# A change to a kernel

A Trainium2 kernel in Tile. Each change is traced through the code before it is run; then its result is given, and at the end why.

## The inputs

The reference program's inputs, by name, type and shape:

~~~text
x: float32 [1, 256, 64, 64]
L0_conv_Wq: float32 [256, 256]
L0_conv_Wk: float32 [256, 256]
L0_conv_Wv: float32 [256, 256]
L0_conv_Wout: float32 [256, 768]
L0_conv_bout: float32 [256]
L1_conv_w_in: float32 [256, 256]
L1_conv_b_in: float32 [256]
L1_conv_dw_w: float32 [256, 1, 3, 3]
L1_conv_dw_b: float32 [256]
L1_conv_ln_g: float32 [256]
L1_conv_ln_b: float32 [256]
L1_conv_w_off: float32 [256, 144]
L1_conv_b_off: float32 [144]
L1_conv_w_mask: float32 [256, 72]
L1_conv_b_mask: float32 [72]
L1_conv_w_out: float32 [256, 256]
L1_conv_b_out: float32 [256]
L1_conv_bn_g: float32 [256]
L1_conv_bn_b: float32 [256]
L1_conv_bn_mean: float32 [256]
L1_conv_bn_var: float32 [256]
L2_attn_wq_w: float32 [256, 256]
L2_attn_wq_b: float32 [256]
L2_attn_wk_w: float32 [256, 256]
L2_attn_wk_b: float32 [256]
L2_attn_wv_w: float32 [256, 256]
L2_attn_wv_b: float32 [256]
L2_attn_wo_w: float32 [256, 256]
L2_attn_wo_b: float32 [256]
L2_attn_wg_w: float32 [1, 1024]
L2_attn_wg_b: float32 [1]
L2_attn_kv_norm_scale: float32 [1, 8, 1, 32, 32]
L2_attn_qk_norm_scale: float32 [1, 8, 1]
L2_ffn_router_w: float32 [8, 256]
L2_ffn_w1: float32 [8, 256, 256]
L2_ffn_b1: float32 [8, 256]
L2_ffn_w2: float32 [8, 256, 256]
L2_ffn_b2: float32 [8, 256]
L3_attn_Wq: float32 [256, 256]
L3_attn_bq: float32 [256]
L3_attn_Wk: float32 [256, 256]
L3_attn_bk: float32 [256]
L3_attn_Wv: float32 [256, 256]
L3_attn_bv: float32 [256]
L3_ffn_Wg: float32 [256, 8]
L3_ffn_bg: float32 [8]
L3_ffn_W1: float32 [8, 256, 1024]
L3_ffn_b1: float32 [8, 1024]
L3_ffn_W2: float32 [8, 1024, 256]
L3_ffn_b2: float32 [8, 256]
~~~

## The kernel

This version passes the check below. Parts that the changes do not touch are left out, as marked.

~~~python
from contextlib import ExitStack
import numpy as np
import concourse.bass as bass
import concourse.tile as tile
from concourse import mybir
from concourse.ap import dram_disjoint_views
from concourse.masks import make_identity
F32 = mybir.dt.float32
BF16 = mybir.dt.bfloat16
I32 = mybir.dt.int32
AF = mybir.ActivationFunctionType
ALU = mybir.AluOpType
AX = mybir.AxisListType
PSUM = bass.MemoryType.PSUM
DRAM = bass.MemoryType.DRAM
P = 128
C = 256
HW = 64
N = HW * HW
NT = N // P
NB = 512
NBLK = N // NB
TPB = NB // P
NH = 8
D = C // NH
NE = 8
# ... lines 27 to 29 left out
HH = HW // 2
# ... lines 31 to 33 left out
TR, TCOL = 8, 16
HC = TCOL // 2
NU = HW // HC
# ... lines 37 to 39 left out
MT = 2 * P
NTILE = 2 * N // MT + NE - 1
MOST = NTILE - 3
NI = MT // P
CX = C + 4
LAG = 2
PP = {}
# ... lines 47 to 53 stand in the diff
NPP = _at
PR = {}
_at = 0
for _name, _n in [
    ("b_omp", 3 * GP), ("b_in", C),
    ("b_qkv2", 3 * C), ("qk_scale", NH), ("wg_b", 1), ("wo_b", C),
    ("bv3", C), ("bg3", NE),
    ("ln_g", C), ("ln_b", C), ("b_om", 3 * GP),
]:
    PR[_name] = slice(_at, _at + _n)
    _at += _n
NPR = _at
def bc(ap, axis, n):
    ap = ap.unsqueeze(axis)
    shape = list(ap.shape)
    shape[axis] = n
    return ap.to_broadcast(shape)
class Net:
    def __init__(self, tc, A):
        self.tc, self.nc, self.A = tc, tc.nc, A
        self.w = {}
        self.r = {}
    def constants(self, pool):
        nc = self.nc
        self.ident = pool.tile([P, P], F32, tag="ident", name="ident")
        make_identity(nc, self.ident)
        self.ones_row = pool.tile([1, P], F32, tag="ones_row", name="ones_row")
        nc.gpsimd.memset(self.ones_row, 1.0)
# ... lines 82 to 87 stand in the diff
        nc.gpsimd.memset(self.grp, 0.125)
        nc.gpsimd.affine_select(out=self.grp, in_=self.grp, pattern=[[-8, 16], [0, 8]], base=0,
                                channel_multiplier=1, compare_op=ALU.is_ge, fill=0.0)
        nc.gpsimd.affine_select(out=self.grp, in_=self.grp, pattern=[[8, 16], [0, 8]], base=7,
                                channel_multiplier=-1, compare_op=ALU.is_ge, fill=0.0)
# ... lines 93 to 101 left out
    def rows(self, pool, first, last):
        lo, hi = PR[first].start, PR[last].stop
        pr = pool.tile([P, hi - lo], F32, tag=f"pr_{first}", name="pr", bufs=1)
        self.nc.scalar.dma_start(out=pr, in_=self.A["pr"][lo:hi].partition_broadcast(P))
        for name, at in PR.items():
            if lo <= at.start and at.stop <= hi:
                self.r[name] = pr[:, at.start - lo : at.stop - lo]
    def par(self, name, i=0, n=1):
        at = PP[name].start + i
        return self.pp[:, at : at + n]
    def row(self, name):
        return self.r[name]
    def mm(self, out, pairs):
        for i, (lhsT, rhs) in enumerate(pairs):
            self.nc.tensor.matmul(out, lhsT, rhs, start=(i == 0), stop=(i == len(pairs) - 1))
# ... lines 117 to 123 left out
    def group_norm(self, x, dst):
        nc, tc = self.nc, self.tc
        with tc.tile_pool(name="gn", bufs=1) as pool:
            mv = pool.tile([P, 2, 2], F32, tag="mv", name="gn_mv")
# ... lines 128 to 140 left out
        with tc.tile_pool(name="gn_ps", bufs=1, space=PSUM) as ps:
# ... lines 142 to 153 left out
    def layer_norm(self, pool, x, out, eps, on_act=False):
        stats, root, scales, apply = self.norm_parts(pool, x, out, eps, on_act)
        stats(range(x.shape[1]))
        root()
        r, shift = scales()
        apply()
        return r, shift
    def norm_parts(self, pool, x, out, eps, on_act):
# ... lines 162 to 164 left out
        room = lambda nm, *more: pool.tile([P, TPB] + list(more), F32, tag=nm, name=nm)[:, :n]
        st, mv = room("ln_st", 6), room("ln_mv", 2)
        got = {}
        def stats(tiles):
            for i in tiles:
                nc.vector.bn_stats(st[:, i, :], x[:, i, :])
# ... lines 171 to 178 stand in the diff
            shift = got["shift"] = room("ln_shift") if on_act else None
            if on_act:
                nc.vector.scalar_tensor_tensor(shift, mv[:, :, 0], -1.0, r, ALU.mult, ALU.mult)
            return r, shift
        def apply():
            r, shift = got["r"], got["shift"]
            for i in range(n):
                if on_act:
                    nc.scalar.activation(to(i), x[:, i, :], AF.Identity, bias=shift[:, i : i + 1], scale=r[:, i : i + 1])
                else:
                    nc.vector.tensor_scalar(to(i), x[:, i, :], mv[:, i, 0:1], r[:, i : i + 1], ALU.subtract, ALU.mult)
        return stats, root, scales, apply
    def to_channels(self, ps_pool, tag, src, dst, *more, on_act=False):
        nc = self.nc
        for k in range(2):
            ps = ps_pool.tile([P, NB], F32, tag=tag, name="tr_ps")
            for i in range(TPB):
                for z, a in enumerate((src,) + more):
                    nc.tensor.matmul(ps[:, i * P : (i + 1) * P], a[:, i, k * P : (k + 1) * P], self.ident, is_transpose=True,
                                     start=(i == 0 and z == 0), stop=(i == TPB - 1 and z == len(more)))
            if k == 0 or on_act:
                nc.scalar.copy(dst[:, k, :], ps)
            else:
                nc.vector.tensor_copy(dst[:, k, :], ps)
    def consts0(self, pool):
# ... lines 204 to 209 left out
        self.gate = pool.tile([P, TR, HW + 1], F32, tag="gate", name="gate")
        nc.gpsimd.memset(self.gate, 1.0)
        nc.gpsimd.memset(self.gate[:, :, 0:1], 0.0)
    def masks0(self, pool, tmp):
# ... lines 214 to 245 left out
            at = tmp.tile([P, 10 * TR], F32, tag="at", name="m_at", bufs=2)[:, : n * w].rearrange("p (n w) -> p n w", n=n)
# ... lines 247 to 250 left out
        for ws, nr, n in ((32, 2, 10), (16, 1, 14)):
            rows = tmp.tile([P, 3, TR], F32, tag=f"rows{ws}", name="m_rows")
            cols = tmp.tile([P, 5, TCOL], F32, tag=f"cols{ws}", name="m_cols")
# ... lines 254 to 278 left out
        for ws, n, rows, halves in made:
# ... lines 280 to 284 left out
        for to, of in ((0, 0), (6, 4)):
            nc.gpsimd.tensor_copy(M[16][:, :, to : to + 2], bc(M[32][:, 1, of : of + 2], 1, 3))
        return M
    def layer0(self, xc, x, xd, done):
        nc, tc = self.nc, self.tc
        mom = self.mom
        with tc.tile_pool(name="l0", bufs=1) as pool, tc.tile_pool(name="l0d", bufs=1, space=DRAM) as dpool:
# ... lines 292 to 304 left out
            ):
# ... lines 306 to 309 left out
                with tc.tile_pool(name="l0m", bufs=1) as tmp, tc.manual_schedule(engines={ET.DVE, ET.Pool, ET.Activation}):
                    root = tmp.tile([P, 1], F32, tag="root", name="m_root")
# ... lines 312 to 314 left out
                    T = tpool.tile([P, HW + 1, HW + 1], F32, tag="T", name="l0_T")
# ... lines 316 to 367 left out
    def channels0(self, hf, y, dst, nb, base, ps, also=None):
        nc = self.nc
        blk = slice(nb * NB, (nb + 1) * NB)
        p = ps.tile([P, NB], F32, tag="qk", name="l0_qk_ps", bufs=3)
        cols = slice(base + hf * P, base + hf * P + P)
# ... lines 373 to 380 left out
        rows = T[:, 1:].rearrange("p (i r) x -> p i r x", r=TR)
        add = lambda o, a: nc.vector.tensor_tensor(o, o, a, ALU.add)
# ... lines 383 to 386 left out
        for go in rest:
# ... lines 388 to 400 left out
            kt4 = wp.tile([P, TPB, P], F32, tag="kt", name="l0_kt")
            ss = wp.tile([P, TPB, 4], F32, tag="ss", name="l0_ss")
            sq = wp.tile([P, TPB, 4, D], F32, tag="sq", name="l0_sq", bufs=1)
# ... lines 404 to 418 left out
        def values(nb, kt4, ss, ps_v):
            ts = slice(nb * TPB, (nb + 1) * TPB)
            vb = wp.tile([P, TPB, P], F32, tag="vb", name="l0_vb") if v is None else v[:, ts, :]
            nc.vector.reciprocal(ss, ss)
            for i, p in zip(range(0, TPB, 2), ps_v):
                vs = vb[:, i : i + 2, :].rearrange("p t (h c) -> p t h c", c=D)
                nc.vector.tensor_mul(vs, p, bc(ss[:, i : i + 2], 3, D))
            nc.sync.dma_start(out=vd[ts].rearrange("t p c -> p t c"), in_=vb)
            return kt4, vb
        def tiles(nb, kt4, vb):
            sums = [ps.tile([P, TPB, D], F32, tag="qk", name="l0_S_ps", bufs=3) for _ in range(2)]
            for i in range(TPB):
                for h in range(4):
                    for b, p in enumerate(sums):
                        half, hp = slice(b * HW, (b + 1) * HW), slice(h * D, (h + 1) * D)
                        self.mm(p[hp, i, :], [(kt4[half, i, hp], vb[half, i, hp])])
            for b, p in enumerate(sums):
                nc.scalar.copy(S[:, nb, b::2, :], p)
# ... lines 437 to 475 left out
        for go in behind:
# ... lines 477 to 489 left out
            pairs = pool.tile([P, NBLK, 4, D], F32, tag="pairs", name="l0_pairs")
# ... lines 491 to 502 left out
            def rows():
                ends, two = S[:, 0:8:7], S[:, 1:7:5]
                plus(ends, R[:, 0:5:4], R[:, 1:6:4])
                plus(two, R[:, 2:7:4], R[:, 3:8:4])
                plus(ends, ends, two)
                for i in range(1, 4):
                    plus(S[:, i], S[:, i - 1], R[:, i + 3])
                    plus(S[:, 7 - i], S[:, 8 - i], R[:, 4 - i])
                nc.sync.dma_start(out=fard[hf], in_=S)
# ... lines 512 to 558 left out
        for I in range(NBLK):
# ... lines 560 to 617 left out
    def region0(self, full, jobs, wp, ps, after, before=None):
# ... lines 619 to 622 left out
        heads = [(pair, j, slice((2 * pair + j) * D, (2 * pair + j + 1) * D)) for j in range(2) for pair in range(2)]
# ... lines 624 to 694 left out
        def scale():
            nc.vector.tensor_mul(o[:, 0, :], o[:, 0, :], rcp[0])
            if hf == 0:
                self.clear_list(I, o[:, 0, :], wp)
        cols = slice(I * NB, (I + 1) * NB)
# ... lines 700 to 708 left out
        def project(m):
            def go():
                p = ps.tile([P, NB], F32, tag="cx", name="l0_x_ps")
                self.mm(p, [(w["w_out0"][:, wi * 2 + hf, m * P : (m + 1) * P], o[:, wi, :]) for wi in range(3)])
                pv = p.rearrange("p (u r c) -> p u r c", u=NU, r=TR)
                xv = xs[:, m, :].rearrange("p (r u c) -> p u r c", r=TR, u=NU)
                nc.vector.tensor_add(xv, xv, pv)
                if hf == 1:
                    nc.vector.bn_stats(st[m][:, I, :], xs[:, m, :])
                if m == 1:
                    nc.sync.dma_start(out=xd.rearrange("m p n -> p m n")[:, :, cols], in_=xs)
            return go
# ... lines 721 to 732 left out
        with tc.tile_pool(name="l1", bufs=1) as pool:
# ... lines 734 to 767 left out
        for at in (0, VW - 2):
# ... lines 769 to 771 left out
        def values(b):
            vs = wp.tile([P, TPB, C], F32, tag="vs", name="l1_v", bufs=2)
            for i in range(0, TPB, 2):
                p = ps.tile([P, 2, C], F32, tag="acc", name="l1_v_ps", bufs=2)
                for j in range(2):
                    r = b * TPB + i + j
                    for kt in range(2):
                        for h in range(2):
                            nc.tensor.matmul(p[h * HW : (h + 1) * HW, j, :], y[:, kt, h, r + 1, 1 : HW + 1],
                                             w["w_in1"][:, kt, :], start=(kt == 0), stop=(kt == 1))
                nc.vector.tensor_add(vs[:, i : i + 2, :], p, bc(self.row("b_in"), 1, 2))
            for h in range(2):
                r0 = HH * h + b * TPB + 2
                nc.sync.dma_start(out=vt[2 : HW + 2, r0 : r0 + TPB, :], in_=vs[h * HW : (h + 1) * HW])
# ... lines 786 to 796 left out
        with self.tc.manual_schedule(engines={mybir.EngineType.PE}):
# ... lines 798 to 840 left out
        mv = wp.tile([P, R, 2], F32, tag="mv", name="l1_mv")
# ... lines 842 to 855 left out
        def norm():
            for r in range(R):
                nc.vector.bn_stats(st[:, r, :], f[r // 2][:, r % 2, :])
                nc.vector.bn_aggr(mv[:, r, :], st[:, r, :])
            rs = self.rstd(wp, mv[:, :, 1], 1e-5, "l1_rstd")
            for i in range(2):
                n.append(wp.tile([P, 2, C], F32, tag="n", name="l1_n"))
                for j in range(2):
                    r = 2 * i + j
                    nc.vector.tensor_scalar(n[i][:, j, :], f[i][:, j, :], mv[:, r, 0:1], rs[:, r : r + 1], ALU.subtract, ALU.mult)
        def turn(i):
            fT.append(wp.tile([P, 2, 2, P], F32, tag="fT", name="fT"))
            p = ps.tile([P, 2, 2, P], F32, tag="c", name="l1_c_ps")
            for j in range(2):
                for kt in range(2):
                    nc.tensor.transpose(p[:, kt, j, :], n[i][:, j, kt * P : (kt + 1) * P], self.ident)
            for kt in range(2):
                nc.scalar.activation(fT[i][:, kt], p[:, kt], AF.Gelu, bias=self.par("ln_b", kt), scale=self.par("ln_g", kt))
        def project(i):
            p = ps.tile([P, 2, 3 * GP], F32, tag="m", name="om_ps")
            for j in range(2):
                self.mm(p[:, j, :], [(fT[i][:, kt, j, :], w["w_om1p"][:, kt, :]) for kt in range(2)])
            nc.vector.tensor_add(om[:, 2 * i : 2 * i + 2, :], p, bc(self.row("b_omp"), 1, 2))
        call = lambda g, *a: lambda: g(*a)
# ... lines 880 to 908 left out
        def across():
            nc.gpsimd.tensor_tensor(ax, hx, bc(om[:, :, 2 * GP :], 2, 3), ALU.mult)
        def columns(kx):
            ks = slice(kx * K3, (kx + 1) * K3)
            tmp = wp.tile([P, R, 2, 3, K3], F32, tag="tmp", name="l1_tmp", bufs=1) if kx else None
# ... lines 914 to 920 left out
        def rows(dy):
            ts = [term(dy - ky, ky) for ky in range(3) if 0 <= dy - ky < 3]
            if len(ts) == 1:
                nc.gpsimd.tensor_copy(wg[:, :, dy], ts[0])
            else:
                nc.gpsimd.tensor_tensor(wg[:, :, dy], ts[0], ts[1], ALU.add)
            if len(ts) == 3:
                nc.gpsimd.tensor_tensor(wg[:, :, dy], wg[:, :, dy], ts[2], ALU.add)
        call = lambda g, *a: lambda: g(*a)
# ... lines 930 to 935 left out
        held = {}
# ... lines 937 to 959 left out
                pr = wp.tile([P, 5, NH, D], F32, tag="pr", name="l1_pr", bufs=3)
# ... lines 961 to 972 left out
        def project(i, aT, m):
            o = ps.tile([P, 2, 2, HW], F32, tag="o", name="l1_o_ps")
            self.mm(o.rearrange("p j h x -> p (j h x)"), [(w["w_out1"][:, kt, m * P : (m + 1) * P], aT[:, kt, :]) for kt in range(2)])
            sl = wp.tile([P, 2, 2, HW], F32, tag="sl", name="sl")
            nc.scalar.activation(sl, o, AF.Silu, bias=bn_t[:, m : m + 1], scale=bn_s[:, m : m + 1])
            xs = sx[:, m, :, 2 * i : 2 * i + 2].rearrange("p h r x -> p r h x")
            nc.vector.tensor_add(xs, xs, sl)
# ... lines 980 to 986 left out
        call = lambda g, *a: lambda: g(*a)
# ... lines 988 to 1013 left out
                        ps = ps_t.tile([P, 2, C], F32, tag="ps", name="pt_ps")
# ... lines 1015 to 1029 left out
        with tc.tile_pool(name="l1a_tok", bufs=4, space=PSUM) as ps:
# ... lines 1031 to 1091 left out
                at = wp.tile([P, T4, GP], F32, tag="at", name="at")
# ... lines 1093 to 1156 left out
    def attn2(self, t, S):
        nc, tc = self.nc, self.tc
        with tc.tile_pool(name="a2", bufs=1) as pool:
            A = {}
            A["qk"] = pool.tile([P, NT, 2 * C], F32, tag="qk", name="a2_qk")
            A["v"] = pool.tile([P, NT, C], F32, tag="v", name="a2_v")
            A["vT"] = pool.tile([P, 2, N], F32, tag="vT", name="a2_vT")
            for nm in ("sim", "gate", "fac"):
                A[nm] = pool.tile([P, 2, NT // 2, NH], F32, tag=nm, name=f"a2_{nm}")
            tri = self.triangle(pool)
            wg_bd = pool.tile([P, 2, P], F32, tag="wg_bd", name="wg_bd")
            self.kv_blocks(pool, None, wg_bd)
            ked = pool.tile([P, 2, D], F32, tag="ked", name="a2_ked")
            nc.sync.dma_start(out=ked, in_=self.A["kvn_ed"].rearrange("(m p d) -> p m d", p=P, d=D))
# ... lines 1171 to 1194 stand in the diff
            with (
                left,
                tc.tile_pool(name="a2x", bufs=2) as wp,
                tc.tile_pool(name="a2x_ps", bufs=1, space=PSUM) as ps,
            ):
                bank = lambda few=False: ps.tile([P, TPB * NE if few else NB], F32, tag="few" if few else "r", name="f_r_ps")
                def route(t0, T):
                    n = A["qk"][:, t0 : t0 + T, :].rearrange("p t c -> p (t c)")[:, : T * CX]
                    nT = A["v"][:, t0 : t0 + T, :].rearrange("p t c -> p (t c)").rearrange("p (a n) -> p a n", a=2)
                    return self.route_parts(t0, T, t, S, wp, n.rearrange("p (i c) -> p i c", c=CX), nT, bank)
# ... lines 1205 to 1211 left out
    def kv_blocks(self, pool, kv_bd, wg_bd):
        nc, A = self.nc, self.A
# ... lines 1214 to 1221 left out
        for h in range(4):
            hp = slice(h * D, (h + 1) * D)
            if kv_bd is not None:
                nc.vector.tensor_copy(kv_bd[hp, :, hp], kvd[hp])
            nc.vector.tensor_mul(wg_bd[hp, :, hp], kvd[hp], bc(wg[hp], 1, 2))
    def triangle(self, pool):
        nc = self.nc
        tri = pool.tile([P, P], F32, tag="tri", name="tri", bufs=1)
        nc.gpsimd.memset(tri, 1.0)
# ... lines 1231 to 1298 stand in the diff
        def product(ti):
            if ti % 8 == 0:
                banks.append(ps.tile([P, 8, 2, D], F32, tag=f"st{ti // 8}", name="a2_st_ps"))
            for m in range(2):
                for h in range(4):
                    hp, at = slice(h * D, (h + 1) * D), slice(m * P + h * D, m * P + (h + 1) * D)
                    nc.tensor.matmul(banks[-1][hp, ti % 8, m, :], A["v"][:, ti, at], A["qk"][:, ti, C + at.start : C + at.stop], start=True, stop=True)
            if ti % 4 == 3 or ti == NT - 2:
                lo = ti // 4 * 4
                nc.scalar.copy(st[:, lo + 1 : ti + 2], banks[-1][:, lo % 8 : ti % 8 + 1])
# ... lines 1309 to 1311 left out
    def attn2_fac(self, A):
        nc, tc = self.nc, self.tc
        ET = mybir.EngineType
        NS, L = NT // 2, 2 * P
# ... lines 1316 to 1319 left out
        ):
            states = self.attn2_states(A, ps)
            def beside(n):
                for go in states[:n]:
                    go()
                del states[:n]
# ... lines 1326 to 1328 left out
            nc.vector.tensor_reduce(seg, self.ident.rearrange("p (s h) -> p s h", h=NH), AX.X, ALU.add)
            nc.vector.tensor_reduce(hot, self.ident.rearrange("p (s h) -> p h s", h=NH), AX.X, ALU.add)
            nc.gpsimd.tensor_copy(hotT.rearrange("p (s h) -> p s h", h=NH), bc(self.ident[:NH, :NH], 1, NS))
            rows = ps.tile([P, 2, 2, P], F32, tag="rows", name="a2_rows")
            for j, nm in enumerate(("gate", "sim")):
                for a in range(2):
                    nc.tensor.transpose(rows[:, j, a, :], A[nm][:, a].rearrange("p s h -> p (s h)"), self.ident)
# ... lines 1336 to 1348 stand in the diff
                for j, f in enumerate(first):
# ... lines 1350 to 1357 stand in the diff
                nc.vector.tensor_reduce(out, z, AX.X, ALU.add)
                return out
            ends = pool.tile([P, 4], F32, tag="ends", name="a2_ends")
            nc.vector.tensor_reduce(ends[:, 0:1], g, AX.X, ALU.add)
            nc.vector.tensor_reduce(ends[:, 1:2], s, AX.X, ALU.max)
# ... lines 1363 to 1366 left out
            c2 = carry([ends[:, 0:1], ends[:, 1:2]], sums_and_tops, (0.0, -3e38), 8)
            mx = pool.tile([P, L + 1], F32, tag="mx", name="a2_mx")
            nc.vector.tensor_copy(mx[:, 0:1], c2[:, 1:2])
            nc.vector.tensor_tensor_scan(mx[:, 1:], s, s, c2[:, 1:2], ALU.max, ALU.max)
            far = pool.tile([P, L], F32, tag="far", name="a2_far")
            nc.scalar.activation(far, mx[:, 1:], AF.Exp, scale=-1.0, bias=c2[:, 1:2])
            nc.vector.tensor_sub(s, s, mx[:, 1:])
            nc.scalar.activation(s, s, AF.Exp)
            dec = pool.tile([P, L], F32, tag="dec", name="a2_dec")
            nc.vector.tensor_sub(dec, mx[:, :L], mx[:, 1:])
            nc.scalar.activation(dec, dec, AF.Exp)
# ... lines 1378 to 1395 stand in the diff
                nc.tensor.transpose(p[:, a, :], s[:, a * P : (a + 1) * P], self.ident)
            nc.vector.tensor_copy(A["fac"].rearrange("p a s h -> p a (s h)"), p)
    def attn2_sum(self, t, A, tri, ked, wp, ps, route):
        nc, w = self.nc, self.w
        ET = mybir.EngineType
        U = NT // 2
        qTs, sms, cTs, R = {}, {}, {}, {}
        room = lambda i: w["w_qkv2"].rearrange("p k n -> p (k n)")[:, i * NB : (i + 1) * NB].rearrange("p (m j n) -> p m j n", m=2, j=2)
        two = lambda u: slice(2 * u, 2 * u + 2)
        keys = lambda ti: A["qk"][:, ti, C:]
# ... lines 1406 to 1413 stand in the diff
                for j in range(2):
                    nc.tensor.transpose(p[:, m, j, :], A["qk"][:, 2 * u + j, m * P : (m + 1) * P], self.ident)
            qTs[u] = room(u % 2)
            nc.scalar.copy(qTs[u], p)
# ... lines 1418 to 1425 left out
                            nc.tensor.matmul(s[:, i, m, j, :], A["vT"][hp, m, (2 * u + j) * P : (2 * u + j + 1) * P], qTs[u][hp, m, j, :],
                                             start=True, stop=True)
# ... lines 1428 to 1454 left out
        def out(u):
            o = ps.tile([P, 2, C], F32, tag="o", name="a2_o_ps")
            for j in range(2):
                self.mm(o[:, j, :], [(cTs[u][:, kt, j, :], w["w_o2"][:, kt, :]) for kt in range(2)])
            nc.vector.tensor_add(t[:, two(u), :], t[:, two(u), :], o)
        def do(u, late, name, *args):
            r, odd = divmod(u - late - 2, 2)
            if not odd and 0 <= r < U // 2:
                if r not in R:
                    R[r] = route(r * TPB, TPB)
# ... lines 1465 to 1479 stand in the diff
                do(u, 2, "move", range(0, 2))
                do(u, 4, "find")
                do(u, 4, "weigh")
# ... lines 1483 to 1486 left out
                if 0 < u <= U:
                    out(u - 1)
                do(u, -1, "stats", range(0, 2))
# ... lines 1490 to 1502 left out
    def attn2_any(self, t):
        nc, tc, w = self.nc, self.tc, self.w
        with tc.tile_pool(name="a2", bufs=1) as pool:
            ctxt = pool.tile([P, NT, C], F32, tag="ctxt", name="ctxt")
            sim = pool.tile([P, NT, NH], F32, tag="sim", name="sim")
            gate = pool.tile([P, NT, NH], F32, tag="gate", name="gate")
# ... lines 1509 to 1514 left out
            ):
                for b in range(NBLK):
                    tiles = slice(b * TPB, (b + 1) * TPB)
# ... lines 1518 to 1527 left out
    def attn2_chunks(self, t, ctxt, sim, gate):
        nc, tc, w, A = self.nc, self.tc, self.w, self.A
        with (
            tc.tile_pool(name="a2c", bufs=1) as pool,
            tc.tile_pool(name="a2w", bufs=2) as wp,
            tc.tile_pool(name="a2_ps", bufs=2, space=PSUM) as ps,
            tc.tile_pool(name="a2_psz", bufs=2, space=PSUM) as ps_z,
        ):
# ... lines 1536 to 1538 left out
            wg_bd = pool.tile([P, 2, P], F32, tag="wg_bd", name="wg_bd")
# ... lines 1540 to 1543 left out
            for b in range(NBLK):
                tiles = slice(b * TPB, (b + 1) * TPB)
                n = wp.tile([P, TPB, C], F32, tag="n", name="a2_n", bufs=1)
                self.layer_norm(wp, t[:, tiles, :], n, 1e-5)
                nT = wp.tile([P, 2, NB], F32, tag="nT", name="a2_nT", bufs=1)
# ... lines 1549 to 1554 left out
                        nc.vector.tensor_add(qkv[:, i, lo:hi], p, self.row("b_qkv2")[:, lo:hi])
                q, k = qkv[:, :, 0:C], qkv[:, :, C : 2 * C]
                tmp = wp.tile([P, TPB, 2 * C], F32, tag="tmp", name="a2_tmp", bufs=1)
# ... lines 1558 to 1560 left out
                nc.vector.tensor_mul(sim[:, tiles, :], sim[:, tiles, :], bc(self.row("qk_scale"), 1, TPB))
                kv = qkv[:, :, C:]
                sq = wp.tile([P, TPB, 2 * C], F32, tag="tmp", name="a2_sq", bufs=1)
                nc.scalar.activation(sq, kv, AF.Square)
                ss = wp.tile([P, TPB, 2 * NH], F32, tag="ss", name="a2_ss")
# ... lines 1566 to 1571 left out
                vT = wp.tile([P, 2, NB], F32, tag="vT", name="a2_vT", bufs=1)
# ... lines 1573 to 1582 left out
                nc.vector.tensor_scalar(g, g, self.row("wg_b"), 0.0, ALU.add, ALU.max)
# ... lines 1584 to 1588 left out
                    before = wp.tile([P, 2, P], F32, tag="before", name="a2_before")
# ... lines 1590 to 1631 left out
            gs = pool.tile([NH, N], F32, tag="gs", name="a2s_gs")
# ... lines 1633 to 1658 left out
        self.before = pool.tile([P, P], F32, tag="before", name="before")
# ... lines 1660 to 1678 left out
        part = self.xs[k * N : (k + 1) * N, :].rearrange("(p a) c -> p a c", p=P)
# ... lines 1680 to 1709 left out
        part = self.route_parts(t0, T, t, S, wp, n, nT, bank)
# ... lines 1711 to 1719 left out
        L = S["L"]
        wr = self.w["w_r2" if L == 2 else "w_g3"]
        tiles = slice(t0, t0 + T)
        small = lambda p: p[:, : T * NE].rearrange("p (i e) -> p i e", e=NE)
        flat = lambda a: a.rearrange("p i e -> p (i e)")
        room = lambda nm, *lead: wp.tile([P] + list(lead) + [TPB, NE], F32, tag=nm, name=nm, bufs=1)
        stats, root, to_scales, apply = self.norm_parts(wp, t[:, tiles, :], n[:, :, :C], 1e-5, L == 2)
# ... lines 1727 to 1732 left out
        def norm():
            apply()
            nc.gpsimd.tensor_copy(n[:, :, C], self.out_row[:, tiles])
        def turn(k, on_act=False):
            p = bank()
            for i in range(T):
                nc.tensor.transpose(p[:, i * P : (i + 1) * P], n[:, i, k * P : (k + 1) * P], self.ident)
            (nc.scalar.copy if on_act or k == 0 else nc.vector.tensor_copy)(nT[:, k, :], p[:, : T * P])
# ... lines 1741 to 1799 left out
        ends = tl([NE], "ends")
        nc.vector.tensor_tensor_scan(ends, self.one.to_broadcast([P, NE]), cnt, 0.0, ALU.mult, ALU.add)
        last = tl([1], "last")
# ... lines 1803 to 1818 left out
        rows = tl([NE], "rows")
# ... lines 1820 to 1837 left out
                tc.tile_pool(name=f"f{S['L']}e", bufs=5 if S["L"] == 2 else 3) as wp,
                tc.tile_pool(name=f"f{S['L']}e_ps", bufs=1, space=PSUM) as ps,
# ... lines 1840 to 1847 left out
        nc, A = self.nc, self.A
        L, tab = S["L"], S["tab"]
# ... lines 1850 to 1869 left out
        def turn(x):
            p = ps.tile([P, 2, MT], F32, tag="x", name="f_x_ps", bufs=2)
            for k in range(2):
                for i in range(NI):
                    nc.tensor.transpose(p[:, k, i * P : (i + 1) * P], x[:, i, k * P : (k + 1) * P], self.ident)
            xT = wp.tile([P, 2, MT], F32, tag="xT", name="f_xT")
            nc.vector.tensor_copy(xT, p)
            return xT
# ... lines 1878 to 1950 left out
        tiles = list(tiles)
        nc.scalar.activation(wp.tile([P, 1], F32, tag="g", name="f_gelu", bufs=1), self.one, AF.Gelu)
# ... lines 1953 to 1977 left out
        part = t[:, b * TPB : (b + 1) * TPB, :]
        for r in range(2):
            nc.vector.tensor_tensor(part, part, y[:, r], ALU.add)
    def moe_state(self, pool, L=2):
# ... lines 1982 to 1988 left out
        with tc.tile_pool(name=f"f{L}", bufs=1) as pool:
# ... lines 1990 to 1997 left out
                    nT = wp.tile([P, 2, NB], F32, tag="nT", name="f_nT")
# ... lines 1999 to 2043 left out
                room = lambda: wp.tile([P, TPB * CX + 2 * NB], F32, tag="room", name="f_room")
# ... lines 2045 to 2061 left out
                def norm(b):
                    mv, r = norms.pop(b)
                    nc.vector.reciprocal(r, r)
                    shift = wp.tile([P, TPB], F32, tag="n_shift", name="a3_shift")
                    nc.vector.scalar_tensor_tensor(shift, mv[:, :, 0], -1.0, r, ALU.mult, ALU.mult)
                    for i in range(TPB):
                        nc.scalar.activation(places(b, i), t[:, b * TPB + i, :], AF.Identity, bias=shift[:, i : i + 1], scale=r[:, i : i + 1])
                places = lambda b, i: vs[:, 2 * b + i // 2, 2 * (i % 2) : 2 * (i % 2) + 2, :].rearrange("p s c -> p (s c)")
                def turn(b, k):
                    if k == 0:
                        kss[b] = wp.tile([P, 2, 8, P], F32, tag="ks", name="a3_ks", bufs=1)
                    p = bank()
                    for i in range(TPB):
                        nc.tensor.matmul(p[:, i * P : (i + 1) * P], places(b, i)[:, k * P : (k + 1) * P], self.ident, is_transpose=True,
                                         start=(i == 0), stop=(i == TPB - 1))
                    nc.scalar.copy(kss[b][:, :, 2 * k : 2 * k + 2, :], p.rearrange("p (r s n) -> p r s n", r=2, s=2))
# ... lines 2078 to 2117 left out
                    kt = wp.tile([P, 8, P], F32, tag="kt", name="a3_kt", bufs=4)
# ... lines 2119 to 2272 left out
        with tc.tile_pool(name="a3", bufs=1) as pool:
            nT = pool.tile([P, 2, N], F32, tag="nT", name="a3_nT")
# ... lines 2275 to 2334 left out
    def run(self, x, out):
        tc, nc = self.tc, self.nc
        with tc.tile_pool(name="const", bufs=1) as cpool, ExitStack() as left:
# ... lines 2338 to 2353 left out
            with tc.tile_pool(name="tok", bufs=1) as tpool:
# ... lines 2355 to 2359 left out
                with tc.tile_pool(name="moe", bufs=1, side="right") as mpool:
                    S = self.moe_state(mpool)
# ... lines 2362 to 2376 left out
        with self.tc.tile_pool(name="flag_ps", bufs=1, space=PSUM) as ps:
# ... lines 2378 to 2388 left out
    def general(self, flag, xd, out):
        tc, nc = self.tc, self.nc
        up = nc.values_load(flag[0:1, 0:1])
# ... lines 2392 to 2413 left out
def lay_out(i):
    i = {k: np.asarray(v) for k, v in i.items()}
    cat = np.concatenate
    cols = lambda a: a.reshape(-1, P).T
    w_om = cat([i["L1_conv_w_off"], i["L1_conv_w_mask"]], 1)
    b_om = cat([i["L1_conv_b_off"], i["L1_conv_b_mask"]])
    at = np.arange(2 * GP).reshape(NH, PT, 2).transpose(2, 1, 0).reshape(-1)
    by_point = cat([at, 2 * GP + np.arange(GP).reshape(NH, PT).T.reshape(-1)])
    split = lambda w: w.reshape(NE, -1, P, w.shape[-1]).transpose(0, 2, 1, 3).reshape(NE * P, -1)
    first = lambda w, b: cat([split(w), b.reshape(NE, -1, P).transpose(0, 2, 1).reshape(NE * P, -1)], 1)
    second = lambda w, b: cat([split(w), np.repeat(b, P, 0)], 1)
    a = {
# ... lines 2426 to 2443 left out
        "f2_w1": first(i["L2_ffn_w1"], i["L2_ffn_b1"]),
        "f2_w2": second(i["L2_ffn_w2"], i["L2_ffn_b2"]),
        "f3_w1": first(i["L3_ffn_W1"], i["L3_ffn_b1"]),
        "f3_w2": second(i["L3_ffn_W2"], i["L3_ffn_b2"]),
    }
    dw = i["L1_conv_dw_w"].reshape(2, P, PT).transpose(1, 0, 2).reshape(P, 2 * PT)
    pp = {
        "bout0": cols(i["L0_conv_bout"]), "dw_w": dw, "dw_b": cols(i["L1_conv_dw_b"]),
# ... lines 2452 to 2458 stand in the diff
        "ln_g": i["L1_conv_ln_g"], "ln_b": i["L1_conv_ln_b"],
        "b_om": b_om, "b_omp": b_om[by_point],
        "b_qkv2": cat([i["L2_attn_wq_b"], i["L2_attn_wk_b"], i["L2_attn_wv_b"]]),
        "qk_scale": i["L2_attn_qk_norm_scale"].reshape(-1), "wg_b": i["L2_attn_wg_b"],
        "bv3": i["L3_attn_bv"], "bg3": i["L3_ffn_bg"], "b_in": i["L1_conv_b_in"], "wo_b": i["L2_attn_wo_b"],
    }
    a["pr"] = cat([pr[k] for k in PR])
    return {k: np.ascontiguousarray(v) for k, v in a.items()}
def kernel(**inputs):
# ... lines 2468 to 2472 left out
    A = {}
    feed = {}
    for name, a in arrays.items():
        A[name] = nc.dram_tensor(f"in_{name}", a.shape, mybir.dt.from_np(a.dtype), kind="ExternalInput").ap()
# ... lines 2477 to 2482 left out
~~~

## The check

Each version is built for the chip and then run in the instruction-level simulator with its race detector on. The run must end, and the outputs must be finite and agree with the reference within bounds. A version can fail by a data race, a semaphore race, a deadlock, NaN or inf, wrong values, a read of memory that it has not written, or a refusal by the build. The simulator fills memory that was never written with NaN and refuses most reads of bytes that still belong to an earlier tile. Tile gives a tile its slot at its first write; tiles of one tag take their slots in the order in which the code first writes them, while other ready work may be reordered; a deadlock over slots is found when the kernel is built. The race detector takes semaphore waits and drains, with what follows from them, as order. Queue order serves between TensorE's matmuls and transposes, except in the row-tile case below; on another engine it does not order a compute instruction's write after an earlier compute instruction's read, whatever the distance. It also counts as data races, when nothing orders them, two engines on one PSUM bank and 32-partition quadrant, reads included; two matmuls from different row tiles of one tiling mode into one bank and quadrant; and two Pool instructions in which different Q7 cores both read or both write the same 16 partitions, the cores being counted from each operand's start partition. A wait on an engine's compute instruction covers its earlier compute instructions. Most reads of SBUF or PSUM bytes last written under another tensor's name are refused, padding included.

## Change 1, to the kernel above

~~~diff
--- before.py
+++ after.py
@@ -47,7 +47,7 @@
 _at = 0
 for _name, _n in [
     ("bout0", 2), ("dw_w", 18), ("dw_b", 2), ("ln_g", 2), ("ln_b", 2), ("b_out", 2), ("bn_g", 2), ("bn_b", 2), ("bn_mean", 2),
-    ("bn_var", 2), ("bq3", 2), ("bk3", 2),
+    ("bn_var", 2), ("bq3", 2), ("bk3", 2), ("bv2", 2),
 ]:
     PP[_name] = slice(_at, _at + _n)
     _at += _n
@@ -82,6 +82,8 @@
         self.one = pool.tile([P, 1], F32, tag="one", name="one")
         nc.gpsimd.memset(self.one, 1.0)
         self.ones_col = self.one
+        self.eps = pool.tile([P, 1], F32, tag="eps", name="eps")
+        nc.gpsimd.memset(self.eps, 1e-5)
         self.flags = pool.tile([P, 3], F32, tag="flags", name="flags")
         self.mom = pool.tile([P, 2, 2], F32, tag="mom", name="mom")
         self.grp = pool.tile([P, 16, 8], F32, tag="grp", name="grp")
@@ -171,8 +173,8 @@
                 nc.vector.bn_aggr(mv[:, i, :], st[:, i, :])
         def root():
             r = got["r"] = room("ln_rstd")
-            nc.vector.tensor_scalar_add(r, mv[:, :, 1], eps)
-            nc.scalar.activation(r, r, AF.Sqrt)
+            assert eps == 1e-5
+            nc.scalar.activation(r, mv[:, :, 1], AF.Sqrt, bias=self.eps[:, 0:1])
         def scales():
             r = got["r"]
             nc.vector.reciprocal(r, r)
@@ -1171,24 +1173,13 @@
             dif = pool.tile([P, 2, D], F32, tag="dif", name="a2_dif")
             nc.vector.tensor_tensor(dif, ked, bc(ked[:, :, 0], 2, D), ALU.not_equal)
             nc.vector.tensor_reduce(self.flags[:, 1:2], dif.rearrange("p m d -> p (m d)"), AX.X, ALU.max)
+            part = pool.tile([P, 4], F32, tag="part", name="a2_part")
+            nc.vector.tensor_reduce(part, self.ident.rearrange("p (h d) -> p h d", d=D), AX.X, ALU.add)
             with (
-                tc.tile_pool(name="a2w", bufs=2) as wp,
+                tc.tile_pool(name="a2w", bufs=1) as wp,
                 tc.tile_pool(name="a2_ps", bufs=2, space=PSUM) as ps,
             ):
-                self.rows(wp, "b_qkv2", "b_qkv2")
-                stages = [self.attn2_project(b, t, A, wg_bd, wp, ps) for b in range(NBLK)]
-                go = lambda b, *names: [stages[b][nm]() for nm in names if 0 <= b < NBLK]
-                with tc.manual_schedule(engines={mybir.EngineType.PE}):
-                    go(0, "norm", "turn")
-                    for b in range(-1, NBLK):
-                        go(b + 2, "norm")
-                        go(b + 1, 0)
-                        go(b, "turn_v", "lengths")
-                        go(b + 1, 1, 2)
-                        go(b, "sims")
-                        go(b + 1, 3)
-                        go(b + 2, "turn")
-                        go(b, "gates")
+                self.attn2_project(t, A, wg_bd, part, wp, ps)
             left = ExitStack()
             A["st"] = left.enter_context(tc.tile_pool(name="a2s", bufs=1)).tile([P, NT, 2, D], F32, tag="st", name="a2_st")
             self.attn2_fac(A)
@@ -1231,68 +1222,155 @@
         nc.gpsimd.affine_select(out=tri, in_=tri, pattern=[[1, P]], base=0, channel_multiplier=-1,
                                 compare_op=ALU.is_ge, fill=0.0)
         return tri
-    def attn2_project(self, b, t, A, wg_bd, wp, ps):
+    def attn2_project(self, t, A, wg_bd, part, wp, ps):
         nc, w = self.nc, self.w
-        tiles = slice(b * TPB, (b + 1) * TPB)
-        pairs = slice(2 * b, 2 * b + 2)
+        ET = mybir.EngineType
         heads = lambda x: x.rearrange("p t (h d) -> p t h d", d=D)
-        of = lambda nm: A[nm].rearrange("p a s h -> p s a h")[:, pairs]
         by_tile = lambda x: x.rearrange("p (s a) h -> p s a h", a=2)
-        q, k, v = A["qk"][:, tiles, 0:C], A["qk"][:, tiles, C:], A["v"][:, tiles, :]
-        vT = A["vT"][:, :, b * NB : (b + 1) * NB]
-        room = lambda: wp.tile([P, TPB, C], F32, tag="room", name="a2_room", bufs=3)
+        tiles = lambda b: slice(b * TPB, (b + 1) * TPB)
+        of = lambda nm, b: A[nm].rearrange("p a s h -> p s a h")[:, 2 * b : 2 * b + 2]
+        q, k, v = (lambda b: A["qk"][:, tiles(b), 0:C]), (lambda b: A["qk"][:, tiles(b), C:]), (lambda b: A["v"][:, tiles(b), :])
+        vT = lambda b: A["vT"][:, :, b * NB : (b + 1) * NB]
+        room = lambda nm: wp.tile([P, TPB, C], F32, tag=nm, name="a2_" + nm)
+        few = ps.tile([P, 2, 4, TPB, NH], F32, tag="few", name="a2_few", bufs=1)
+        qk_bias = wp.tile([P, 2 * C], F32, tag="qk_bias", name="a2_qk_bias")
+        nc.scalar.dma_start(out=qk_bias, in_=self.A["pr"][PR["b_qkv2"].start :][: 2 * C].partition_broadcast(P))
         held = {}
-        def norm():
-            held["n"] = wp.tile([P, TPB, C], F32, tag="n", name="a2_n", bufs=1)
-            self.layer_norm(wp, t[:, tiles, :], held["n"], 1e-5, on_act=True)
-        def turn():
-            held["nT"] = wp.tile([P, 2, NB], F32, tag="nT", name="a2_nT", bufs=1)
-            self.to_channels(ps, "a", held["n"], held["nT"], on_act=True)
-        def project(i):
-            ti, nT = b * TPB + i, held["nT"]
-            for dst, lo, hi in ((A["qk"][:, ti, :], 0, 2 * C), (A["v"][:, ti, :], 2 * C, 3 * C)):
-                p = ps.tile([P, hi - lo], F32, tag="b", name="a2_qkv_ps", bufs=4)
-                self.mm(p, [(nT[:, kt, i * P : (i + 1) * P], w["w_qkv2"][:, kt, lo:hi]) for kt in range(2)])
-                nc.vector.tensor_add(dst, p, self.row("b_qkv2")[:, lo:hi])
-        def lengths():
-            ss = wp.tile([P, 2, TPB, NH], F32, tag="ss", name="a2_ss")
-            for j, x in ((1, v), (0, k)):
-                sq = room()
-                nc.scalar.activation(sq, x, AF.Square)
-                nc.vector.tensor_reduce(ss[:, j], heads(sq), AX.X, ALU.add)
-            held["tmp"] = room()
-            nc.gpsimd.tensor_tensor(held["tmp"], q, k, ALU.mult)
-            nc.vector.tensor_scalar_max(ss, ss, 1e-24)
-            nc.scalar.activation(ss, ss, AF.Sqrt)
-            held["r"] = wp.tile([P, TPB, NH], F32, tag="r", name="a2_r")
-            nc.vector.tensor_mul(held["r"], ss[:, 0], ss[:, 1])
-            nc.vector.reciprocal(held["r"], held["r"])
-        def sims():
-            sim = wp.tile([P, TPB, NH], F32, tag="sim", name="a2_simt")
-            nc.vector.tensor_reduce(sim, heads(held["tmp"]), AX.X, ALU.add)
-            nc.vector.tensor_tensor(of("sim"), by_tile(sim), bc(bc(self.row("qk_scale"), 1, 2), 1, 2), ALU.mult)
-        def turn_v():
-            self.to_channels(ps, "a", v, vT, on_act=True)
-        def gates():
-            u = room()
+        def of_block(b):
+            if b not in held:
+                n = wp.tile([P, TPB, C], F32, tag="n", name="a2_n")
+                held[b] = {"n": n, "few": few[:, b % 2]}
+                held[b].update(zip(("stats", "root", "scales", "apply"), self.norm_parts(wp, t[:, tiles(b), :], n, 1e-5, True)))
+            return held[b]
+        def turn(b):
+            h = held[b]
+            h["nT"] = wp.tile([P, 2, NB], F32, tag="nT", name="a2_nT", bufs=2)
+            for m in range(2):
+                p = ps.tile([P, NB], F32, tag="a", name="tr_ps")
+                for i in range(TPB):
+                    nc.tensor.transpose(p[:, i * P : (i + 1) * P], h["n"][:, i, m * P : (m + 1) * P], self.ident)
+                nc.scalar.copy(h["nT"][:, m, :], p)
+        def values(b):
+            h = held[b]
+            h["sq"] = wp.tile([P, 2, NB], F32, tag="sq", name="a2_sq")
+            for m in range(2):
+                p = ps.tile([P, NB], F32, tag="a", name="a2_v_ps")
+                self.mm(p, [(w["w_qkv2"][:, kt, 2 * C + m * P : 2 * C + (m + 1) * P], h["nT"][:, kt, :]) for kt in range(2)])
+                nc.scalar.activation(vT(b)[:, m, :], p, AF.Identity, bias=self.par("bv2", m))
+                nc.scalar.activation(h["sq"][:, m, :], p, AF.Square, bias=self.par("bv2", m))
+        def value_lengths(b):
+            h = held[b]
+            for i in range(TPB):
+                for m in range(2):
+                    nc.tensor.matmul(h["few"][:, 0, i, 4 * m : 4 * m + 4], h["sq"][:, m, i * P : (i + 1) * P], part, start=True, stop=True)
+        def value_rows(b):
+            for i in range(0, TPB, 2):
+                p = ps.tile([P, 2, C], F32, tag="a", name="a2_vb_ps")
+                for j in range(2):
+                    for m in range(2):
+                        nc.tensor.transpose(p[:, j, m * P : (m + 1) * P], vT(b)[:, m, (i + j) * P : (i + j + 1) * P], self.ident)
+                nc.scalar.copy(v(b)[:, i : i + 2, :], p)
+        def project(b, which):
+            for i in which:
+                p = ps.tile([P, 2 * C], F32, tag="b", name="a2_qkv_ps", bufs=3)
+                self.mm(p, [(held[b]["nT"][:, kt, i * P : (i + 1) * P], w["w_qkv2"][:, kt, : 2 * C]) for kt in range(2)])
+                nc.vector.tensor_add(A["qk"][:, b * TPB + i, :], p, qk_bias)
+        def squares(b):
+            held[b]["ksq"] = room("u")
+            nc.scalar.activation(held[b]["ksq"], k(b), AF.Square)
+        def across(b, half):
+            h = held[b]
+            if half == 0:
+                h["dot"] = room("dot")
+            at = slice(2 * half, 2 * half + 2)
+            nc.gpsimd.tensor_tensor(h["dot"][:, at], q(b)[:, at], k(b)[:, at], ALU.mult)
+        def lengths(b):
+            h = held[b]
+            nc.vector.tensor_reduce(h["few"][:, 1], heads(h["ksq"]), AX.X, ALU.add)
+            nc.vector.tensor_scalar_max(h["few"][:, 0:2], h["few"][:, 0:2], 1e-24)
+            h["kl"] = wp.tile([P, TPB, NH], F32, tag="kl", name="a2_kl", bufs=2)
+            nc.scalar.activation(h["few"][:, 0], h["few"][:, 0], AF.Sqrt)
+            nc.scalar.activation(h["kl"], h["few"][:, 1], AF.Sqrt)
+        def sims(b):
+            h = held[b]
+            nc.vector.tensor_reduce(h["few"][:, 2], heads(h["dot"]), AX.X, ALU.add)
+            nc.vector.tensor_tensor(of("sim", b), by_tile(h["few"][:, 2]), bc(bc(self.row("qk_scale"), 1, 2), 1, 2), ALU.mult)
+        def inverse(b):
+            h = held[b]
+            h["r"] = wp.tile([P, TPB, NH], F32, tag="r", name="a2_r", bufs=2)
+            nc.vector.tensor_mul(h["few"][:, 0], h["few"][:, 0], h["kl"])
+            nc.vector.reciprocal(h["r"], h["few"][:, 0])
+        def mixes(b):
+            h = held[b]
+            h["u"] = room("u")
             for i in range(0, TPB, 2):
                 p = ps.tile([P, 2, 2, P], F32, tag="u", name="a2_u_ps")
                 for j in range(2):
                     for m in range(2):
-                        self.mm(p[:, j, m, :], [(vT[:, m, (i + j) * P : (i + j + 1) * P], wg_bd[:, m, :])])
-                nc.vector.tensor_mul(u[:, i : i + 2, :], p.rearrange("p t m c -> p t (m c)"), k[:, i : i + 2, :])
-            g = wp.tile([P, TPB, NH], F32, tag="g", name="a2_g")
-            nc.vector.tensor_reduce(g, heads(u), AX.X, ALU.add)
-            nc.vector.tensor_mul(g, g, held["r"])
-            nc.vector.tensor_scalar(g, g, self.row("wg_b"), 0.0, ALU.add, ALU.max)
-            nc.vector.tensor_mul(g, g, g)
-            nc.vector.tensor_scalar_add(g, g, 1e-5)
-            nc.scalar.copy(of("gate"), by_tile(g))
-            nc.vector.tensor_mul(g, g, held["r"])
-            nc.gpsimd.tensor_tensor(heads(k), heads(k), bc(g, 3, D), ALU.mult)
-        call = lambda i: lambda: project(i)
-        return {"norm": norm, "turn": turn, "lengths": lengths, "sims": sims, "turn_v": turn_v, "gates": gates,
-                **{i: call(i) for i in range(TPB)}}
+                        self.mm(p[:, j, m, :], [(vT(b)[:, m, (i + j) * P : (i + j + 1) * P], wg_bd[:, m, :])])
+                nc.vector.tensor_mul(h["u"][:, i : i + 2, :], p.rearrange("p t m c -> p t (m c)"), k(b)[:, i : i + 2, :])
+        def mixed(b):
+            nc.vector.tensor_reduce(held[b]["few"][:, 3], heads(held[b]["u"]), AX.X, ALU.add)
+        def gates(b):
+            h = held[b]
+            g, r = h["few"][:, 3], h["r"]
+            nc.vector.tensor_mul(g, g, r)
+            up = wp.tile([P, TPB, NH], F32, tag="up", name="a2_up", bufs=2)
+            nc.vector.tensor_scalar(up, g, self.row("wg_b"), 0.0, ALU.add, ALU.max)
+            nc.vector.scalar_tensor_tensor(g, g, self.row("wg_b"), up, ALU.add, ALU.mult)
+            nc.vector.tensor_scalar_add(of("gate", b), by_tile(g), 1e-5)
+            gr = wp.tile([P, TPB, NH], F32, tag="gr", name="a2_gr", bufs=2)
+            nc.vector.scalar_tensor_tensor(gr, g, 1e-5, r, ALU.add, ALU.mult)
+            nc.gpsimd.tensor_tensor(heads(k(b)), heads(k(b)), bc(gr, 3, D), ALU.mult)
+        def bias(b):
+            nc.gpsimd.tensor_tensor(t[:, tiles(b), :], t[:, tiles(b), :], bc(self.row("wo_b"), 1, TPB), ALU.add)
+        def norm(b):
+            of_block(b)["scales"]()
+            held[b]["apply"]()
+        with self.tc.manual_schedule(engines={ET.PE, ET.DVE, ET.Activation, ET.Pool}):
+            for b in range(2):
+                of_block(b)["stats"](range(TPB))
+                held[b]["root"]()
+            norm(0)
+            turn(0)
+            values(0)
+            norm(1)
+            for b in range(NBLK):
+                last = b == NBLK - 1
+                project(b, (0, 1))
+                across(b, 0)
+                if b > 0:
+                    mixes(b - 1)
+                if b + 1 < NBLK:
+                    turn(b + 1)
+                if b + 2 < NBLK:
+                    of_block(b + 2)["stats"](range(2))
+                project(b, (2, 3))
+                across(b, 1)
+                if b > 0:
+                    mixed(b - 1)
+                squares(b)
+                value_lengths(b)
+                if b > 0:
+                    inverse(b - 1)
+                    gates(b - 1)
+                value_rows(b)
+                if b + 1 < NBLK:
+                    values(b + 1)
+                if b + 2 < NBLK:
+                    held[b + 2]["stats"](range(2, TPB))
+                    held[b + 2]["root"]()
+                lengths(b)
+                if last:
+                    mixes(b)
+                if b + 2 < NBLK:
+                    norm(b + 2)
+                sims(b)
+                bias(b)
+                if last:
+                    mixed(b)
+                    inverse(b)
+                    gates(b)
     def attn2_states(self, A, ps):
         nc = self.nc
         st, banks = A["st"], []
@@ -1336,13 +1414,13 @@
             gs_ = pool.tile([P, 2, L], F32, tag="gs_", name="a2_gs_")
             nc.vector.tensor_copy(gs_, rows.rearrange("p j a n -> p j (a n)"))
             g, s = gs_[:, 0, :], gs_[:, 1, :]
-            def carry(ends, scan, first, fill):
+            def carry(ends, scan, first, fill, wait=lambda: None):
                 R = pool.tile([P, len(ends), NS], F32, tag="R", name="a2_R")
                 for j, e in enumerate(ends):
                     nc.vector.tensor_scalar(R[:, j, :], seg, e, None, ALU.mult)
                 p = ps.tile([NH, len(ends), NS], F32, tag="c8", name="a2_c8")
-                beside(fill)
                 self.mm(p.rearrange("p j s -> p (j s)"), [(hot, R.rearrange("p j s -> p (j s)"))])
+                wait()
                 c = pool.tile([NH, len(ends), NS], F32, tag="c", name="a2_c")
                 nc.vector.tensor_copy(c, p)
                 x = pool.tile([NH, len(first), NS + 1], F32, tag="x", name="a2_x")
@@ -1350,8 +1428,8 @@
                     nc.vector.memset(x[:, j, 0:1], f)
                 scan(x[:, :, 1:], c)
                 p = ps.tile([P, len(first), NS], F32, tag="back", name="a2_back")
-                beside(1)
                 self.mm(p, [(hotT, x[:, :, 0:NS])])
+                beside(fill)
                 z = pool.tile([P, len(first), NS], F32, tag="z", name="a2_z")
                 nc.vector.tensor_tensor(z, p, bc(seg, 1, len(first)), ALU.mult)
                 out = pool.tile([P, len(first)], F32, tag=f"out{len(first)}", name="a2_carry")
@@ -1378,18 +1456,18 @@
             gs = pool.tile([P, L], F32, tag="gs", name="a2_gs")
             nc.vector.tensor_tensor_scan(gs, one.to_broadcast([P, L]), g, c2[:, 0:1], ALU.mult, ALU.add)
             nc.vector.tensor_scalar_add(gs, gs, 1e-5)
+            upto = pool.tile([P, L], F32, tag="upto", name="a2_upto")
             tot = pool.tile([P, L], F32, tag="tot", name="a2_tot")
             nc.vector.tensor_tensor_scan(tot, dec, s, 0.0, ALU.mult, ALU.add)
             c1 = carry([tot[:, L - 1 : L], far[:, L - 1 : L]],
                        lambda x, c: nc.vector.tensor_tensor_scan(x[:, 0, :], c[:, 1, :], c[:, 0, :], 0.0, ALU.mult, ALU.add),
-                       (0.0,), 12)
+                       (0.0,), 12, lambda: nc.vector.reciprocal(upto, gs))
             nc.vector.scalar_tensor_tensor(tot, far, c1[:, 0:1], tot, ALU.mult, ALU.add)
             nc.vector.tensor_scalar_add(tot, tot, 1e-5)
             nc.vector.reciprocal(tot, tot)
             nc.vector.tensor_mul(s, s, tot)
             nc.scalar.activation(s, s, AF.Silu)
-            nc.vector.reciprocal(gs, gs)
-            nc.vector.scalar_tensor_tensor(s, s, 1.0, gs, ALU.add, ALU.mult)
+            nc.vector.scalar_tensor_tensor(s, s, 1.0, upto, ALU.add, ALU.mult)
             beside(len(states))
             p = ps.tile([P, 2, P], F32, tag="fac", name="a2_fac_ps")
             for a in range(2):
@@ -1406,8 +1484,6 @@
         def scale(u):
             qh = A["qk"][:, two(u), 0:C].rearrange("p t (h d) -> p t h d", d=D)
             nc.gpsimd.tensor_tensor(qh, qh, bc(A["fac"][:, :, u, :], 3, D), ALU.mult)
-        def bias(u):
-            nc.gpsimd.tensor_tensor(t[:, two(u), :], t[:, two(u), :], bc(self.row("wo_b"), 1, 2), ALU.add)
         def turn(u):
             p = ps.tile([P, 2, 2, P], F32, tag="r", name="a2_qT_ps")
             for m in range(2):
@@ -1465,15 +1541,12 @@
                 R[r][name](*args)
         with self.tc.manual_schedule(engines={ET.PE, ET.DVE, ET.Activation, ET.Pool}):
             scale(0)
+            turn(0)
             scale(1)
-            bias(0)
-            turn(0)
             scores(0)
-            for u in range(2, U):
-                scale(u)
-                bias(u - 1)
-            bias(U - 1)
             for u in range(U + 6):
+                if u + 2 < U:
+                    scale(u + 2)
                 if u + 1 < U:
                     turn(u + 1)
                 do(u, 1, "norm")
@@ -2452,7 +2525,7 @@
         "ln_g": cols(i["L1_conv_ln_g"]), "ln_b": cols(i["L1_conv_ln_b"]), "b_out": cols(i["L1_conv_b_out"]),
         "bn_g": cols(i["L1_conv_bn_g"]), "bn_b": cols(i["L1_conv_bn_b"]),
         "bn_mean": cols(i["L1_conv_bn_mean"]), "bn_var": cols(i["L1_conv_bn_var"]),
-        "bq3": cols(i["L3_attn_bq"]), "bk3": cols(i["L3_attn_bk"]),
+        "bq3": cols(i["L3_attn_bq"]), "bk3": cols(i["L3_attn_bk"]), "bv2": cols(i["L2_attn_wv_b"]),
     }
     a["pp"] = cat([pp[k] for k in PP], 1)
     pr = {
~~~

### Trace

1. Hunks in order.
- `PP` gains `("bv2", 2)`; `NPP` grows by 2 and `lay_out` adds the matching columns.
- `constants` adds `self.eps`, [P,1], memset to 1e-5.
- `root()` becomes one Sqrt activation with `bias=self.eps[:, 0:1]`; the DVE add goes.
- `attn2`: new `part` [P,4]; pool `a2w` goes from `bufs=2` to `bufs=1`; the call of `rows` goes; one call of `attn2_project`.
- `attn2_project`: rewritten, with tags n, nT, sq, u, dot, kl, r, up, gr, qk_bias, and PSUM tags a, b, u, few; manual order on PE, DVE, Activation and Pool.
- `attn2_fac`: `beside` moves, a `wait` callback is added, new `upto` [P,L].
- `attn2_sum`: `bias` goes, `scale` and `turn` move.
- `lay_out`: `bv2` from `L2_attn_wv_b`.

2. `PP`/`bv2`. `a["pp"] = cat([pp[k] for k in PP], 1)` follows the order of `PP`, and `cols` of 256 values gives 2 columns. `par("bv2", m)` is a [P,1] column holding channel m*128+p, which is the partition order of `p` in `values`. The width of the `pp` tile is on a left-out line.

3. `root`. Sqrt of variance plus bias replaces add then Sqrt: the same value. `self.eps` is written in `constants` under its own name. Both printed direct callers, `route_parts` and `attn2_chunks`, give 1e-5, so `assert eps == 1e-5` holds there; other callers are left out.

4. PSUM banks of `a2_ps`. Tag a has 2 slots, b 3, u 2, few 1: 8 banks. `few` is 2*4*4*8 = 256 floats, 1 KiB, within one bank. Does it fit? Yes, 8 of 8.

5. Does `start=True` into `few` spoil neighbours? `value_lengths` issues single matmuls with start and stop. The Trainium skill's PSUM page says that first_mm clears written bits over the bank but not data, and nothing accumulates in `few`. DVE results of the other block in that bank stay. Accesses of PE, DVE and ACT to this one tensor are serialized by Tile's bank tracking.

6. Legality of PSUM operands. Two PSUM inputs on one DVE instruction would be wrong. `tensor_mul(few[:,0], few[:,0], kl)`: kl is SBUF. `tensor_mul(g, g, r)`: r is SBUF. `scalar_tensor_tensor(g, g, wg_b, up)`: up is SBUF. `gr`: g in PSUM, r in SBUF. `mixes`: p in PSUM, k in SBUF. Pool instructions take q, k, dot, gr, t, all SBUF. Writes to `few` are fp32. Each has one PSUM tensor input at most.

7. Values. `part[p,h]` sums the identity over d, so it is 1 where p//32 = h; the matmul of `sq` with `part` gives [token, 4 heads] at `4*m`. Lengths of v go to few[:,0], of k to few[:,1]; r is 1/(|v||k|) as before. The gate: x*max(x,0) equals relu(x) squared, then +1e-5. These agree with the removed code.

8. Slots of the norm tiles. `norm_parts` is called with `wp`, and its helper is printed unchanged: `room = lambda nm, *more: pool.tile([P, TPB] + list(more), F32, tag=nm, name=nm)[:, :n]`. No `bufs` is passed, so ln_st, ln_mv, ln_rstd and ln_shift each have the pool's count, now 1. Does any second block write one of them while the first is still needed?

9. The prologue by hand:
- b=0: `of_block(0)["stats"](range(TPB))` does bn_stats into st0 and bn_aggr into mv0, taking the only ln_mv slot. `root` writes r0, taking the only ln_rstd slot.
- b=1: `of_block(1)["stats"]` does bn_stats into st1. st0 was last read by bn_aggr of block 0, already earlier on DVE, so ln_st is free. Then bn_aggr writes mv1, its first write, and needs the ln_mv slot.
- Readers of mv0: the Sqrt of root 0, and `nc.vector.scalar_tensor_tensor(shift, mv[:, :, 0], -1.0, r, ...)` in `scales` of block 0, since `on_act` is True.
- That read is issued by `norm(0)`, written after the loop `for b in range(2)`.

10. Could the scheduler pull the block 0 read ahead of mv1's write? The code stands under `self.tc.manual_schedule(engines={ET.PE, ET.DVE, ET.Activation, ET.Pool})`, which holds DVE to the written order. bn_aggr of block 1 stands before the scales of block 0 on DVE. The slot is released only after all accessors of mv0, including those scales. So bn_aggr(1) waits for scales(0), and scales(0) stands behind bn_aggr(1) in the same order: a cycle.

11. The same on ln_rstd: `root` of block 1 writes r1 on Activation and needs r0 released; r0 is read by `apply` of block 0, an Activation instruction standing later. That is a second cycle, independent of the first.

12. The loop itself, for comparison. Trip 0: stats(2) comes after norm(1), so mv1 and r1 have been read by then. Middle trip 3: stats(5) after norm(4) at the end of trip 2. Trip 5 starts block 7's stats after norm(6); trips 6 and 7 start none. One slot serves here. n is likewise safe: norm(b+2) follows turn(b+1). Only the two-block prologue overlaps. The old code had `bufs=2` for these tags.

13. Other one-slot tags. u: `squares(b)` follows `mixed(b-1)`, and `lengths(b)` reads ksq before `mixes(b)`; closed. dot: `across(b,0)` follows `sims(b-1)`; closed. sq: `values(b+1)` follows `value_lengths(b)`; closed. kl, r, up, gr, nT have two slots.

14. `attn2_fac`. `upto` is written by `wait()` during the second carry, before its read; gs precedes it on DVE. The pops of `states` end at `beside(len(states))`. In `attn2_sum`, `scale(u + 2)` at trip u precedes `turn(u+2)` at trip u+1; scale(0) and scale(1) precede the loop. The `bias` work moves to the projection, after that block's stats, with `wo_b` from a left-out load.

15. Ranking. The cycle over the single ln_mv slot is met on every schedule, since the written order fixes it, and is found over slots when the kernel is built. Nothing earlier in the printed changes fails. The forecast is a deadlock at the build.

Verdict before the run: it deadlocks (chance of passing: 7 in 100).

### Result

The version deadlocked.

~~~text
DeadlockException: Deadlock detected!
Tile ln_mv_16396 (needed by I-16398, InstBNStatsAggregate from kernel.py::173) is waiting for a slot of tag 'ln_mv' (without tag= or offset=, a tile's tag is its name) of pool 'a2w' (bufs=1); all of that tag's slots are held by ln_mv_16383.
If the tiles on a line above must be live at the same time, raise bufs= for their tag or give some of them another tag.
  line 2552, in kernel: with tile.TileContext(nc) as tc:
~~~

## Trying a fix

Steps 9 and 10 found this fault: `ln_mv_16383` is block 0's tile and `ln_mv_16398`'s aggregate belongs to block 1, at `kernel.py::173` with `bufs=1` in `a2w`. Step 11's `ln_rstd` cycle needs the same cure: `norm(0)` ahead of block 1's statistics, which costs no SBUF.

~~~diff
--- before.py
+++ after.py
@@ -1329,8 +1329,9 @@
             held[b]["apply"]()
         with self.tc.manual_schedule(engines={ET.PE, ET.DVE, ET.Activation, ET.Pool}):
-            for b in range(2):
-                of_block(b)["stats"](range(TPB))
-                held[b]["root"]()
+            of_block(0)["stats"](range(TPB))
+            held[0]["root"]()
             norm(0)
+            of_block(1)["stats"](range(TPB))
+            held[1]["root"]()
             turn(0)
             values(0)
~~~

The last readers of block 0's `ln_mv` and `ln_rstd` now precede block 1's first writes on DVE and Activation, so both cycles close. `norm(1)` still follows `turn(0)`, which frees `n`. No space is added. The remaining risk is a fault that the build stop hid: the shared `few` bank, the moved `beside` calls, or a left-out caller or load. The printed orders look consistent, so passing is likelier than not. Chance of passing: 77 in 100.

The patched version passed the check.

The patched version passed, so the reordered prologue is enough for the build and the simulator; it was not run on a chip. The text before the patch misnames the waiting tile: the message calls it `ln_mv_16396`, and `I-16398` is the instruction, block 1's aggregate, that needs it. No run separates the `ln_mv` and `ln_rstd` parts of the patch. It cures the fault and adds no space. It gives up block 1's statistics standing ahead of block 0's norm. A `bufs=2` on these tags in `room` of `norm_parts` would be another place.

## Why change 1 failed

The deciding rule is that Tile gives a tile its slot at its first write and frees the slot only after all accessors of the tile. With one slot, the next tile's first write waits for every accessor of the old tile, so none of them may itself wait for that write, through data or through the held order of an engine. Here the `scales` of block 0 stood behind block 1's first `bn_aggr` on DVE. Before the change, `a2w` had two slots for each tag whose helper passes no `bufs`, so two blocks' statistics could be live together.

On a chip. The build stops while the instructions are being ordered, so no program exists and nothing reaches a chip.

The trace in hindsight. The forecast was right. Steps 8 to 10 decided it, and they hold. Step 3 miscounts the callers: `attn2_chunks` reaches `norm_parts` only through `layer_norm`, and the printed direct call in the new `attn2_project`, which also gives 1e-5, is not named; the assert holds there too. Step 11's second cycle, over `ln_rstd`, is sound by the code but was not shown by a run, since the message names only `ln_mv`; the patched version puts `apply` of block 0 ahead of `root` of block 1 and so lacks it. Step 10 took it that `manual_schedule` holds the written order, whose definition is not printed; the message and the pass agree with this. Left-out lines remain behind step 2 (width of the `pp` tile), step 3 (other callers) and step 14 (the `wo_b` load). The patched version keeps every other hunk of the change, so its pass agrees with steps 4 to 7 and 12 to 14, though no run tested one of them alone.

To carry over. When a pool's `bufs` is lowered and the work is put in a hand-written order, find the tags created by shared helpers without their own `bufs`, and count how many of their tiles are live before the last reader of the first, the prologue included.
